# Attention pipeline on the tensor engine: earlier output transpose in another PSUM bank, full-width transposes of the row maxima, and a reordered vector-engine prologue

A Trainium2 kernel in raw Bass, reviewed for correctness before it was run.

## The reference

~~~python
import numpy as np
import jax
import jax.numpy as jnp
def _softmax(x, axis=-1):
    return jax.nn.softmax(x, axis=axis)
def _gelu(x):
    return jax.nn.gelu(x, approximate=True)
def _silu(x):
    return jax.nn.silu(x)
def _sigmoid(x):
    return jax.nn.sigmoid(x)
def _layernorm(x, axis=-1, eps=1e-05):
    m = jnp.mean(x, axis=axis, keepdims=True)
    v = jnp.var(x, axis=axis, keepdims=True)
    return (x - m) / jnp.sqrt(v + eps)
def _scatter_add(tgt, idx, src, axis=0):
    return tgt.at[idx].add(src)
def _segment_sum(src, seg, n):
    return jax.ops.segment_sum(src, seg, n)
kernel_name = 'mk_xattn_ffn_d1_seqx_r8_ae4e09'
def setup_inputs(seed: int=0):
    np.random.seed(seed)
    _w = jnp.asarray
    def _rec_inputs():
        import jax
        import jax.numpy as jnp
        _rk = jax.random.key(seed)
        x = 7.22e-05 + 1 * jax.random.normal(jax.random.fold_in(_rk, 1), (8, 128, 128), jnp.float32)
        _lenS = 128 - jax.random.randint(jax.random.fold_in(_rk, 7), (8,), 0, max(1, 128 // 4) + 1, jnp.int32)
        _lenS2 = 128 - jax.random.randint(jax.random.fold_in(_rk, 8), (8,), 0, max(1, 128 // 4) + 1, jnp.int32)
        _ctx_1024P = jax.random.normal(jax.random.fold_in(_rk, 11), (8, 16, 128), jnp.float32)
        _ctx_1024c = jax.random.dirichlet(jax.random.fold_in(_rk, 511), 0.3 * jnp.ones((16,), jnp.float32), (8, 128))
        _ctx_1024t = jnp.einsum('bsk,bkd->bsd', _ctx_1024c, _ctx_1024P)
        _ctx_1024t = _ctx_1024t * jax.lax.rsqrt(jnp.mean(jnp.square(_ctx_1024t)) + 1e-12) * 0.953939
        ctx_1024 = 4.13588e-05 + 0.999923 * (_ctx_1024t + 0.3 * jax.random.normal(jax.random.fold_in(_rk, 611), (8, 128, 128), jnp.float32))
        return (x, ctx_1024)
    x, ctx_1024 = _rec_inputs()
    def _L0_xattn_setup():
        import jax, jax.numpy as jnp
        import numpy as np
        N_HEAD = 16
        D_MODEL = 128
        D_K = D_MODEL // N_HEAD
        key = jax.random.key(seed)
        ks = jax.random.split(key, 11)
        B, S = (4, 256)
        s = 1.0 / np.sqrt(D_MODEL)
        return {'q': jax.random.normal(ks[0], (B, S, D_MODEL), jnp.float32), 'k': jax.random.normal(ks[1], (B, S, D_MODEL), jnp.float32), 'v': jax.random.normal(ks[2], (B, S, D_MODEL), jnp.float32), 'wq': jax.random.normal(ks[3], (D_MODEL, D_MODEL), jnp.float32) * s, 'bq': jax.random.normal(ks[4], (D_MODEL,), jnp.float32) * s, 'wk': jax.random.normal(ks[5], (D_MODEL, D_MODEL), jnp.float32) * s, 'bk': jax.random.normal(ks[6], (D_MODEL,), jnp.float32) * s, 'wv': jax.random.normal(ks[7], (D_MODEL, D_MODEL), jnp.float32) * s, 'bv': jax.random.normal(ks[8], (D_MODEL,), jnp.float32) * s, 'wo': jax.random.normal(ks[9], (D_MODEL, D_MODEL), jnp.float32) * s, 'bo': jax.random.normal(ks[10], (D_MODEL,), jnp.float32) * s}
    _L0_xattn_all = _L0_xattn_setup()
    _L0_xattn_in = {k: v for k, v in _L0_xattn_all.items() if k in ('wq', 'bq', 'wk', 'bk', 'wv', 'bv', 'wo', 'bo')}
    del _L0_xattn_all
    def _L0_ffn_setup():
        import jax, jax.numpy as jnp
        import numpy as np
        E = 32
        K = 4
        H = 128
        F = 128
        LIMIT = 7.0
        ALPHA = 1.702
        EPS = 1e-05
        def _rmsnorm(x, scale):
            t = x * jax.lax.rsqrt(jnp.mean(x * x, axis=-1, keepdims=True) + EPS)
            return t * scale
        def _swiglu(h):
            glu = jnp.minimum(h[..., ::2], LIMIT)
            lin = jnp.clip(h[..., 1::2], -LIMIT, LIMIT)
            return glu * jax.nn.sigmoid(ALPHA * glu) * (lin + 1.0)
        key = jax.random.key(seed)
        ks = jax.random.split(key, 8)
        B, S = (1, 128)
        x = jax.random.normal(ks[0], (B, S, H), dtype=jnp.float32)
        norm_scale = jnp.ones((H,), dtype=jnp.float32)
        gate_w = jax.random.normal(ks[1], (E, H), dtype=jnp.float32) * 0.02
        gate_b = jnp.zeros((E,), dtype=jnp.float32)
        w1 = jax.random.normal(ks[2], (E, 2 * F, H), dtype=jnp.float32) * 0.02
        b1 = jnp.zeros((E, 2 * F), dtype=jnp.float32)
        w2 = jax.random.normal(ks[3], (E, H, F), dtype=jnp.float32) * 0.02
        b2 = jnp.zeros((E, H), dtype=jnp.float32)
        return {'x': x, 'norm_scale': norm_scale, 'gate_w': gate_w, 'gate_b': gate_b, 'w1': w1, 'b1': b1, 'w2': w2, 'b2': b2}
    _L0_ffn_all = _L0_ffn_setup()
    _L0_ffn_in = {k: v for k, v in _L0_ffn_all.items() if k in ('norm_scale', 'gate_w', 'gate_b', 'w1', 'b1', 'w2', 'b2')}
    del _L0_ffn_all
    return {'x': x, 'ctx_1024': ctx_1024, 'L0_xattn_wq': _L0_xattn_in['wq'], 'L0_xattn_bq': _L0_xattn_in['bq'], 'L0_xattn_wk': _L0_xattn_in['wk'], 'L0_xattn_bk': _L0_xattn_in['bk'], 'L0_xattn_wv': _L0_xattn_in['wv'], 'L0_xattn_bv': _L0_xattn_in['bv'], 'L0_xattn_wo': _L0_xattn_in['wo'], 'L0_xattn_bo': _L0_xattn_in['bo'], 'L0_ffn_norm_scale': _L0_ffn_in['norm_scale'], 'L0_ffn_gate_w': _L0_ffn_in['gate_w'], 'L0_ffn_gate_b': _L0_ffn_in['gate_b'], 'L0_ffn_w1': _L0_ffn_in['w1'], 'L0_ffn_b1': _L0_ffn_in['b1'], 'L0_ffn_w2': _L0_ffn_in['w2'], 'L0_ffn_b2': _L0_ffn_in['b2']}
def reference(x, ctx_1024, L0_xattn_wq, L0_xattn_bq, L0_xattn_wk, L0_xattn_bk, L0_xattn_wv, L0_xattn_bv, L0_xattn_wo, L0_xattn_bo, L0_ffn_norm_scale, L0_ffn_gate_w, L0_ffn_gate_b, L0_ffn_w1, L0_ffn_b1, L0_ffn_w2, L0_ffn_b2):
    import jax
    import jax.numpy as jnp
    def _L0_xattn_ref(q, k, v, wq, bq, wk, bk, wv, bv, wo, bo):
        import jax, jax.numpy as jnp
        import numpy as np
        N_HEAD = 16
        D_MODEL = 128
        D_K = D_MODEL // N_HEAD
        B, S, _ = q.shape
        def proj(x, w, b):
            y = x @ w.T + b
            return y.reshape(B, -1, N_HEAD, D_K).transpose(0, 2, 1, 3)
        qh = proj(q, wq, bq)
        kh = proj(k, wk, bk)
        vh = proj(v, wv, bv)
        scale = jnp.sqrt(jnp.float32(D_K))
        scores = jnp.einsum('bhsd,bhtd->bhst', qh, kh) / scale
        attn = jax.nn.softmax(scores, axis=-1)
        out = jnp.einsum('bhst,bhtd->bhsd', attn, vh)
        out = out.transpose(0, 2, 1, 3).reshape(B, S, D_MODEL)
        return out @ wo.T + bo
    def _L0_ffn_ref(x, norm_scale, gate_w, gate_b, w1, b1, w2, b2):
        import jax, jax.numpy as jnp
        import numpy as np
        E = 32
        K = 4
        H = 128
        F = 128
        LIMIT = 7.0
        ALPHA = 1.702
        EPS = 1e-05
        def _rmsnorm(x, scale):
            t = x * jax.lax.rsqrt(jnp.mean(x * x, axis=-1, keepdims=True) + EPS)
            return t * scale
        def _swiglu(h):
            glu = jnp.minimum(h[..., ::2], LIMIT)
            lin = jnp.clip(h[..., 1::2], -LIMIT, LIMIT)
            return glu * jax.nn.sigmoid(ALPHA * glu) * (lin + 1.0)
        B, S, _ = x.shape
        t = _rmsnorm(x, norm_scale)
        g = t @ gate_w.T + gate_b
        tf = t.reshape(-1, H)
        gf = g.reshape(-1, E)
        T = tf.shape[0]
        vals, idx = jax.lax.top_k(gf, K)
        w = jax.nn.softmax(vals, axis=-1)
        combine = jnp.zeros((T, E), dtype=tf.dtype).at[jnp.arange(T)[:, None], idx].add(w)
        h1 = jnp.einsum('th,efh->tef', tf, w1) + b1
        h = _swiglu(h1)
        hw = h * combine[:, :, None]
        out = jnp.einsum('tef,ehf->th', hw, w2) + combine @ b2
        return x + out.reshape(B, S, H)
    x = x + _L0_xattn_ref(_layernorm(x, axis=-1), ctx_1024, ctx_1024, L0_xattn_wq, L0_xattn_bq, L0_xattn_wk, L0_xattn_bk, L0_xattn_wv, L0_xattn_bv, L0_xattn_wo, L0_xattn_bo)
    x = x + _L0_ffn_ref(_layernorm(x, axis=-1), L0_ffn_norm_scale, L0_ffn_gate_w, L0_ffn_gate_b, L0_ffn_w1, L0_ffn_b1, L0_ffn_w2, L0_ffn_b2)
    return x
_drawn_inputs = setup_inputs
def setup_inputs(seed=0):
    import zlib
    import numpy as np
    out = dict(_drawn_inputs(seed))
    spreads = {'L0_ffn_norm_scale': (1.0, 0.6),
     'L0_ffn_gate_b': (0.0, 0.46),
     'L0_ffn_b1': (0.0, 0.8),
     'L0_ffn_b2': (0.0, 0.336)}
    factors = {'L0_xattn_bq': 2.918, 'L0_xattn_bk': 8.0, 'L0_ffn_w1': 8.0, 'L0_ffn_w2': 7.645}
    for name, (base, spread) in spreads.items():
        noise = np.random.default_rng([zlib.crc32(name.encode()), seed]).standard_normal(out[name].shape)
        drawn = base * np.exp(spread * noise) if base else spread * noise
        out[name] = jnp.asarray(drawn.astype(out[name].dtype))
    for name, factor in factors.items():
        out[name] = (out[name] * factor).astype(out[name].dtype)
    return out
~~~

## The kernel before

This version passed the check below.

Parts that the change does not touch are left out, as marked.

~~~python
from contextlib import ExitStack
import numpy as np
import concourse.bass as bass
from concourse import mybir
F32 = mybir.dt.float32
BF16 = mybir.dt.bfloat16
I32 = mybir.dt.int32
U32 = mybir.dt.uint32
ALU = mybir.AluOpType
ACT = mybir.ActivationFunctionType
AX = mybir.AxisListType
P = 128
B = 8
D = 128
H = 16
DK = D // H
G = 4
HP = H // 2
E = 32
K = 4
FF = 128
TOK = B * P
C = 64
UNITS = 64
TILES = 48
PAIRS = TILES // 2
FIRST = E
SINGLES = E // 2
DOUBLE = UNITS - TILES
WB = 8
PE_ROWS = (1, 3, 5, 7)
U = 4
ITEMS = [(0,), (1,)] + [(2 * q, 2 * q + 1) for q in range(1, PAIRS)]
START = 3
BEFORE = [sum(map(len, ITEMS[:i])) for i in range(len(ITEMS) + 1)]
PARTS = ((0, 1), (1, 4), (4, 8))
ROW = D + 4
LIMIT = 7.0
ROUND = 3.0 * 2.0 ** 22
ALPHA = 1.702
EPS = 1e-5
C_ID, C_TRI, C_IOTA, C_BASE, C_CODE, C_P, C_DUMMY = 0, 128, 256, 288, 320, 352, 353
C_PAIR = C_DUMMY + TILES
C_NEXT, C_HALF, C_PART, C_MASK = C_PAIR + 1, C_PAIR + 2, C_PAIR + 3, C_PAIR + 4
C_BQ, C_BK, C_BV, C_END = C_MASK + 4, C_MASK + 8, C_MASK + 9, C_MASK + 11
C_BQF = C_MASK + 10
GH = H // G
SLOTS = 3
SUMMED = B - 3
# ... lines 50 to 78 left out
def build(nc, x, ctxT, wqkvT, woT, bo, scale, gateT, gate_b, w12T, b12, blank, consts, out):
    ctx = ExitStack()
    def sb(name, shape, dt=F32):
        return ctx.enter_context(nc.sbuf_tensor(name, shape, dt))
    def sem(name):
        return ctx.enter_context(nc.semaphore(name))
    with ctx:
        routed = nc.dram_tensor("routed", (E * TOK, ROW), F32, kind="Internal").ap()
        returned = nc.dram_tensor("returned", (K * TOK + C * E + TILES * P, D), F32, kind="Internal").ap()
# ... lines 88 to 174 left out
        a_i = sb("a_i", [UNITS, 1])
        m_i = sb("m_i", [UNITS, 1])
        r0_i = sb("r0_i", [UNITS, 1])
        diag = sb("diag", [UNITS, 4, UNITS])
        tab = sb("tab", [1, 2, UNITS], I32)
        inv = sb("inv", [P, 3, TILES])
        aside = sb("aside", [P, TILES])
        xt = sb("xt", [P, TILES, ROW])
        xtT = sb("xtT", [P, 2, 2, P])
        glu = sb("glu", [P, 2, 2, FF])
        lin = sb("lin", [P, 2, 2, FF])
        sg = sb("sg", [P, 2, 2, FF])
        gs = sb("gs", [P, 2, 2, FF])
        hid = sb("hid", [P, 2, 2, FF])
        hidT = sb("hidT", [P, 2, 2, P])
        dest_all = sb("dest_all", [P, TILES], U32)
        fin = w12_sb[:, :, :].rearrange("p e c -> p (e c)")[:, 0:B * K * D].rearrange("p (b k d) -> p b k d", b=B, k=K)
        acc = y_all
        y_slots = [pT[:, i // 2, 1, 2 * (i % 2):2 * (i % 2) + 2, :] for i in range(U)]
        scores = [ctx.enter_context(nc.psum_tensor(f"scores{i}", [P, 1024], F32)) for i in range(2)]
        bank = [scores[0][:, 0:512], scores[0][:, 512:1024], scores[1][:, 0:512], scores[1][:, 512:1024]]
        bank += [ctx.enter_context(nc.psum_tensor(f"bank{i}", [P, 512], F32))[:, :] for i in range(4, 8)]
        mT_ps = [bank[4][:, 0:P], bank[6][:, 0:P]]
        v_ps = bank[7][:, 0:2 * D].rearrange("p (r d) -> p r d", r=2)
        onT_ps = bank[6][:, P:2 * P]
        wo_ps = bank[5][:, P:P + D]
        tT_ps = bank[5][:, 2 * P:3 * P]
        g_ps = bank[5][:, 3 * P:3 * P + E]
        rank_ps = bank[6][:, 2 * P:2 * P + E]
        bo_ps = bank[5][:, 0:P]
        tT_late = bank[1][:, 0:P]
        g_late = bank[0][:, 0:E]
        cst_ld = sem("cst_ld")
        qa_mm = sem("qa_mm")
        qb_mm = sem("qb_mm")
        kT_mm = sem("kT_mm")
        v_mm = sem("v_mm")
        qa_done = sem("qa_done")
        qb_done = sem("qb_done")
        kT_done = sem("kT_done")
        max_done = [sem("max_done0"), sem("max_done1")]
        split_done = [sem("split_done0"), sem("split_done1")]
        bo_mm = sem("bo_mm")
        bo_done = sem("bo_done")
        mT_mm = [sem("mT_mm0"), sem("mT_mm1")]
        mT_done = [sem("mT_done0"), sem("mT_done1")]
        rows_done = sem("rows_done")
        wqkv_ld = sem("wqkv_ld")
        ln_ld = sem("ln_ld")
# ... lines 224 to 337 left out
        def weighted_sum(engine, bs):
            engine.wait_ge(w_done, 1)
            engine.wait_ge(xr_done, B)
            for k in range(K):
                for b in bs:
# ... lines 343 to 346 left out
                    engine.scalar_tensor_tensor(out=acc[:, b, :], in0=fin[:, b, k, :], scalar=w_all[:, b, k:k + 1],
                                                in1=acc[:, b, :] if k else xr[:, b, :],
                                                op0=ALU.mult, op1=ALU.add).then_inc(acc_done[b], 1)
        @block.sync
        def _(sp):
# ... lines 352 to 402 left out
        def _(pool):
            pool.memset(half_neg[:, :], -0.5).then_inc(pool_set, 1)
            pool.memset(v_ext[:, :, :, :], 0.0).then_inc(pool_set, 1)
            pool.memset(mx[:, :, :], 0.0).then_inc(pool_set, 1)
            pool.memset(rows[:, :, :, D:ROW], 0.0).then_inc(pool_set, 1)
            pool.memset(bias_tab[:, :], 0.0).then_inc(btab_set, 1)
# ... lines 409 to 420 left out
            root_one(1)
            pool.wait_ge(cst_ld, 16)
            pool.tensor_scalar(m_sum[:, :], cst[:, C_BASE:C_BASE + E], 1.0 / P, None, ALU.mult).then_inc(msum_done, 1)
            pool.tensor_scalar(less_base[:, :], cst[:, C_BASE:C_BASE + E], -1.0 / P, None, ALU.mult).then_inc(msum_done, 1)
            pool.tensor_scalar(oh_first[:, :], cst[:, C_IOTA:C_IOTA + E], cst[:, C_PART:C_PART + 1], None,
                               ALU.is_equal).then_inc(btab_set, 1)
            for i in range(3):
                pool.wait_ge(x_ld[i], 16)
# ... lines 429 to 460 left out
            def write_codes(r):
                if r >= SLOTS:
                    pool.wait_ge(sent[r % SLOTS], 16 * K * (r // SLOTS))
                pool.sem_inc(pool_turn, 1)
                pool.tensor_copy(rows[:, r % SLOTS, :, D], cst[:, C_CODE + K * r:C_CODE + K * (r + 1)]).then_inc(code_set, 1)
            def add_counts(r):
                pool.wait_ge(rank_mm, r + 1)
# ... lines 468 to 502 left out
        def _(act):
            act.dma_start(wqkv_sb[:, :], wqkvT).then_inc(wqkv_ld, 16)
            act.dma_start(cst[:, :], consts).then_inc(cst_ld, 16)
            ctx_rows = ctxT.rearrange("i (b t) -> i b t", b=B)
            act.dma_start(cT_all[:, 1:4, :], ctx_rows[:, 1:4]).then_inc(c_ld[1], 16)
            act.dma_start(bo_sb[:, :], bo.to_broadcast([P, D])).then_inc(ln_ld, 16)
            act.dma_start(sc_sb[:, :], scale.to_broadcast([P, D])).then_inc(ln_ld, 16)
            act.dma_start(gb_sb[:, :], gate_b.to_broadcast([P, E])).then_inc(ln_ld, 16)
            def copy(dst, src):
                return act.activation(dst, src, ACT.Copy)
            def by_row(src):
                return src.rearrange("p (b s) -> p b s", s=P)
            def take_y(i, src):
                lo, hi = PARTS[i]
                act.wait_ge(yT_mm, i + 1)
                copy(yT_all[:, lo:hi, :], by_row(src)).then_inc(yT_done, 1)
            def take_q(src):
                act.wait_ge(qa_mm, 1)
                for j in range(GH // 2):
                    act.activation(qm[:, 4:8, j, :], by_row(src), ACT.Identity, bias=cst[:, C_BQ + j:C_BQ + j + 1],
                                   scale=cst[:, C_MASK + j:C_MASK + j + 1]).then_inc(qa_done, 1)
            def take_k(i, src):
                lo, hi = PARTS[i]
                act.wait_ge(kT_mm, i + 1)
                act.activation(kT_sb[:, lo:hi, :], by_row(src), ACT.Identity,
                               bias=cst[:, C_BK:C_BK + 1]).then_inc(kT_done, 1)
            def take_v(r):
                act.wait_ge(v_mm, max(r + 1, 2))
                copy(v_ext[:, r % 2, :, 0:DK], v_ps[:, r % 2, :].rearrange("p (h d) -> p h d", h=H)).then_inc(v_done, 1)
            def round_bias(i):
# ... lines 533 to 539 left out
                copy(bias_tab[0:n, :], src).then_inc(btab_part, 1)
            def exp_half(half, r):
                act.wait_ge(st_mm[half], r + 1)
                act.activation(pT[:, half, :, :, :], scores[half][:, :].rearrange("p (j i s) -> p j i s", j=2, i=HP // 2),
                               ACT.Exp, scale=float(DK) ** -0.5).then_inc(exp_done[half], 1)
            take_y(0, bank[0][:, 0:P])
            act.wait_ge(cst_ld, 16)
            take_k(0, bank[4][:, 0:P])
            def take_x2(c):
# ... lines 549 to 556 left out
            def take_on(c):
                act.wait_ge(onT_mm, c + 1)
                copy(onT[:, :], onT_ps).then_inc(onT_done, 1)
            def take_o(b):
                act.wait_ge(pv_mm, b + 1)
# ... lines 562 to 565 left out
            for s in range(B):
# ... lines 567 to 571 left out
                if b >= 0:
                    exp_half(1, b)
                act.wait_ge(mT_mm[0], a + 1)
                copy(mT_sb[0:64, :], mT_ps[0][0:64, :]).then_inc(mT_done[0], 1)
                if s == 0:
                    take_k(1, bank[6][:, P:4 * P])
# ... lines 578 to 588 left out
                if c >= 1:
                    take_t(c, tT_ps)
                act.wait_ge(mT_mm[1], a + 1)
                copy(mT_sb[64:128, :], mT_ps[1][64:128, :]).then_inc(mT_done[1], 1)
                if s == 0:
                    take_k(2, bank[7])
# ... lines 595 to 677 left out
        def _(pe):
            def busy(k, b=7):
                for _ in range(k):
                    pe.matmul(bank[b], ones_bf[:, :], ones_bf[:, None, :].to_broadcast([P, 4, P]), start=True, stop=True)
            pe.wait_ge(const_set, 1)
            busy(9)
            def turn_y(i, dst):
# ... lines 685 to 689 left out
            def project_k(i, dst):
                lo, hi = PARTS[i]
                pe.wait_ge(c_ld[i], 16)
                pe.matmul(dst, wqkv_sb[:, D:2 * D], cT_all[:, lo:hi, :], start=True, stop=True).then_inc(kT_mm, 1)
            def project_q(i, dst):
                lo, hi = PARTS[i]
                pe.wait_ge(yT_done, i + 1)
                return pe.matmul(dst, wqkv_sb[:, 0:D], yT_all[:, lo:hi, :], start=True, stop=True)
            def project_v(r):
                pe.matmul(v_ps[:, r % 2, :], cT_all[:, r, :], wqkv_sb[:, 2 * D:3 * D], start=True, stop=True).then_inc(v_mm, 1)
            def group(g):
                return slice(32 * g, 32 * g + 32)
# ... lines 702 to 706 left out
            def shifted(g, r, j):
                return pe.matmul(bank[g][:, j * P:(j + 1) * P], kT_sb[group(g), r, :], qm[group(g), r, j, :],
                                 start=False, stop=True)
            def scores_block(half, row_plain, row_shifted):
                mine, other = (2 * half, 2 * half + 1), (2 - 2 * half, 3 - 2 * half)
                def shifts(j):
# ... lines 713 to 715 left out
                def products(j):
                    if row_shifted is not None:
                        for g in other:
                            ins = shifted(g, row_shifted, j)
                        if j == GH - 1:
                            ins.then_inc(st_mm[1 - half], 1)
                def plains(j):
                    if row_plain is not None:
                        for g in mine:
                            ins = plain(g, row_plain, j)
                        if j == GH - 1:
                            ins.then_inc(s_mm[half], 1)
                shifts(0)
                products(0)
                shifts(1)
                plains(0)
                plains(1)
                products(1)
                plains(2)
                shifts(2)
                plains(3)
                products(2)
                shifts(3)
                products(3)
            def weigh_values(half, par):
                for g in range(2):
                    for j in range(GH):
                        ins = pe.matmul(bank[7][32 * j:32 * j + 32, (2 * half + g) * P:(2 * half + g + 1) * P],
                                        v_ext[:, par, GH * (2 * half + g) + j, :], pT[:, half, g, j, :], start=True, stop=True)
                return ins
            def turn_max(half, r):
                pe.wait_ge(split_done[half], r + 1)
                pe.matmul(mT_ps[half][64 * half:64 * half + 64, :], mx[:, 2 * half:2 * half + 2, :], id_bf[:, :],
                          start=True, stop=True).then_inc(mT_mm[half], 1)
            def turn_on(c):
                pe.wait_ge(on_done, c + 1)
                pe.transpose(onT_ps, on[:, :], ident).then_inc(onT_mm, 1)
            def project_o(c):
                pe.wait_ge(xbo_done, c + 1)
                pe.matmul(wo_ps, ident, xbo[:, c, :], start=True, stop=False)
                pe.wait_ge(onT_done, c + 1)
                pe.matmul(wo_ps, onT[:, :], wo_sb[:, :], start=False, stop=True).then_inc(wo_mm, 1)
            def rank(e):
                pe.wait_ge(m_done, e + 1)
                pe.wait_ge(msum_done, min(e, SUMMED) + 2)
                pe.matmul(rank_ps, tri_bf[:, :], counts_of(e), start=True, stop=False)
                for late in range(SUMMED, e):
                    pe.matmul(rank_ps, ones_bf[:, :], counts_of(late), start=False, stop=False)
                pe.matmul(rank_ps, ones_bf[:, :], m_sum[:, :], start=False, stop=True).then_inc(rank_mm, 1)
            def turn_o(b):
                pe.wait_ge(oT_done, b + 1)
                for g in range(G):
                    ins = pe.transpose(bank[4][:, g * P:(g + 1) * P], oT[:, g, :], ident)
                ins.then_inc(o_mm, 1)
            def turn_t(c, dst):
                pe.wait_ge(tmp_done, c + 1)
                pe.transpose(dst, tmp[:, :], ident).then_inc(tT_mm, 1)
            def gate(c, dst):
                pe.wait_ge(tT_done, c + 1)
                pe.matmul(dst, tT[:, :], gate_sb[:, :], start=True, stop=True).then_inc(gate_mm, 1)
            pe.wait_ge(wqkv_ld, 16)
            project_k(0, bank[4][:, 0:P])
            pe.wait_ge(cst_ld, 16)
            turn_y(0, bank[0])
            busy(1)
            project_q(0, bank[2][:, 0:P]).then_inc(qb_mm, 1)
            busy(2)
            for s in range(B):
# ... lines 784 to 788 left out
                    pe.wait_ge(kT_done, 2)
                    pe.wait_ge(qb_done, 4)
                if s == 4:
                    pe.wait_ge(qa_done, 2)
                    pe.wait_ge(qb_done, 8)
                if b >= 0:
                    pe.wait_ge(exp_done[0], b + 1)
                    pe.wait_ge(mT_done[1], b + 1)
                scores_block(0, a, b if b >= 0 else None)
                if s == 0:
                    scores_block(1, 0, None)
                    turn_y(1, bank[5])
                    project_k(1, bank[6][:, P:4 * P])
                    project_v(0)
                    project_v(1)
                    pe.wait_ge(const_set, 4)
                    turn_max(0, 0)
                    project_q(1, bank[5][:, 0:3 * P]).then_inc(qb_mm, 1)
                if s == 1:
                    pe.wait_ge(const_set, 5)
                    pe.wait_ge(wo_ld, 32)
                    pe.matmul(bo_ps, cst[:, C_BV:C_BV + 1].to_broadcast([P, P]), wo_sb[:, :],
                              start=True, stop=True).then_inc(bo_mm, 1)
                    pe.wait_ge(kT_done, 3)
                if c >= 0:
                    turn_on(c)
                if b >= 0:
                    if b >= 1:
                        pe.wait_ge(oT_done, b)
                    pe.wait_ge(v_done, b + 2 if b + 2 < B else B)
                    weigh_values(0, b % 2)
                if c >= 0:
                    if c >= 1:
                        pe.wait_ge(g_done, c)
                        project_o(c)
                if s >= 1:
                    turn_max(0, a)
                if b >= 0:
                    pe.wait_ge(exp_done[1], b + 1)
                    weigh_values(1, b % 2).then_inc(pv_mm, 1)
                if e >= 0:
                    rank(e)
                pe.wait_ge(mT_done[0], a + 1)
                scores_block(1, a if s else None, a)
                if s == 0:
                    pe.wait_ge(kT_done, 2)
                    turn_max(1, 0)
                    pe.wait_ge(v_done, 2)
                    project_k(2, bank[7])
                else:
                    if s == 1:
                        pe.wait_ge(bo_done, 1)
                        turn_y(2, bank[5])
                    if c == 0:
                        pe.wait_ge(qa_done, 2)
                        pe.wait_ge(qb_done, 8)
                        project_o(0)
                    turn_o(b)
                    if a < B - 1:
                        project_v(a + 1)
                    if c >= 1:
                        pe.wait_ge(x2_done, c + 1)
                        turn_t(c, tT_ps)
                    if e >= 0:
                        pe.wait_ge(plhot_done, e + 1)
                    turn_max(1, a)
                    if s == 1:
                        project_q(2, bank[5]).then_inc(qa_mm, 1)
                    if c == 0:
                        pe.wait_ge(x2_done, 1)
                        turn_t(c, tT_ps)
                    if c >= 0:
                        gate(c, g_ps)
            pe.wait_ge(exp_done[0], B)
            pe.wait_ge(mT_done[1], B)
            turn_on(B - 2)
            scores_block(0, None, B - 1)
            pe.wait_ge(onT_done, B - 1)
            rank(B - 3)
            pe.wait_ge(g_done, B - 2)
            project_o(B - 2)
            pe.wait_ge(oT_done, B - 1)
            weigh_values(0, (B - 1) % 2)
            pe.wait_ge(exp_done[1], B)
            weigh_values(1, (B - 1) % 2).then_inc(pv_mm, 1)
            turn_t(B - 2, tT_late)
            busy(1, 3)
            turn_o(B - 1)
            gate(B - 2, g_late)
            busy(2, 3)
            pe.wait_ge(plhot_done, B - 2)
            turn_on(B - 1)
            pe.wait_ge(x2_done, B - 1)
            busy(2, 3)
            project_o(B - 1)
            rank(B - 2)
            busy(3, 3)
            turn_t(B - 1, tT_late)
            busy(2, 3)
            pe.wait_ge(g_done, B - 1)
# ... lines 889 to 893 left out
            for late in range(SUMMED, B):
                pe.matmul(bank[7][0:UNITS, 0:E], ones_bf[:, 0:UNITS], counts_of(late), start=False, stop=False)
            pe.matmul(bank[7][0:UNITS, 0:E], ones_bf[:, 0:UNITS], less_base[:, :], start=False, stop=True).then_inc(cnt_mm, 1)
            pe.wait_ge(plan_step, 2)
            busy(9)
            pe.wait_ge(diag_done, 1)
            pe.wait_ge(plhot_done, B)
            pe.matmul(bank[6][:, 0:4 * UNITS], ones_f[0:UNITS, :], diag[:, :, :], start=True, stop=True).then_inc(plan_mm, 1)
            def turn_rows(i):
                q = ITEMS[i][0] // 2
# ... lines 904 to 925 left out
            def pstep(i):
# ... lines 927 to 945 left out
                if i >= 1:
# ... lines 947 to 955 left out
                    for h in range(len(ITEMS[i - 1])):
                        pe.transpose(bank[6 + h][:, 0:P], hid[:, 1 - par, h, :], ident).then_inc(hidT_mm, 1)
                    if START <= i < len(ITEMS) - 1:
                        pe.wait_ge(xtT_done, i)
# ... lines 960 to 995 left out
        def _(dve):
            dve.memset(ones_bf[:, :], 1.0).then_inc(const_set, 1)
            dve.memset(ones_f[:, :], 1.0).then_inc(const_set, 1)
            def stats(lo, hi):
                for b in range(lo, hi):
                    dve.bn_stats(st1[:, b, :], x_sb[:, b, :]).then_inc(st1_done, 1)
            def variance(lo, hi):
                for b in range(lo, hi):
                    dve.wait_ge(st1_done, b + 1)
                    dve.bn_aggr(mv1[:, b, :], st1[:, b, :]).then_inc(mv1_done, 1)
                dve.wait_ge(mv1_done, hi)
                dve.tensor_scalar(ve1[:, lo:hi], mv1[:, lo:hi, 1], EPS, None, ALU.add).then_inc(ve1_done, 1)
            def normalise(i):
                dve.wait_ge(rs1_done, i + 1)
                for b in range(*PARTS[i]):
                    dve.tensor_scalar(y_all[:, b, :], x_sb[:, b, :], mv1[:, b, 0:1], rs1[:, b:b + 1],
                                      ALU.subtract, ALU.mult).then_inc(y_done, 1)
            def take_q(r, src, js):
                shape = [P, js.stop - js.start, P]
                dve.scalar_tensor_tensor(out=qm[:, r, js, :], in0=src[:, None, :].to_broadcast(shape),
                                         scalar=cst[:, C_BQF:C_BQF + 1],
                                         in1=cst[:, C_MASK + js.start:C_MASK + js.stop, None].to_broadcast(shape),
                                         op0=ALU.add, op1=ALU.mult).then_inc(qb_done, 1)
            dve.wait_ge(x_ld[0], 16)
            stats(0, 1)
            variance(0, 1)
            normalise(0)
            dve.wait_ge(x_ld[1], 16)
            stats(1, 4)
            variance(1, 4)
            dve.wait_ge(cst_ld, 16)
            dve.wait_ge(qb_mm, 1)
            take_q(0, bank[2][:, 0:P], slice(0, GH))
            normalise(1)
            dve.tensor_copy(id_bf[:, :], ident).then_inc(const_set, 1)
            dve.tensor_scalar(sel[:, :, :], cst[:, C_IOTA:C_IOTA + GH, None].to_broadcast([P, GH, P]),
                              cst[:, C_PAIR:C_PAIR + 1], -1.0, ALU.is_equal, ALU.mult).then_inc(const_set, 1)
            def row_max(half, r):
                mine = slice(2 * half, 2 * half + 2)
                dve.wait_ge(s_mm[half], r + 1)
                if r >= 1:
                    dve.wait_ge(mT_mm[half], r)
                dve.tensor_reduce(mx_words[:, mine, 0:GH], scores[half][:, :].rearrange("p (g j t) -> p g j t", g=2, j=GH),
                                  AX.X, ALU.max).then_inc(max_done[half], 1)
                dve.wait_ge(max_done[half], r + 1)
                dve.tensor_tensor(mx_parts[:, mine, 0:GH, 0], mx_words[:, mine, 0:GH], mx_parts[:, mine, 0:GH, 1],
                                  ALU.subtract).then_inc(split_done[half], 1)
            def row_counts(e):
                dve.wait_ge(hot_done, e + 1)
                if e <= SUMMED:
                    dve.wait_ge(msum_done, e + 2)
                with nc.allow_low_precision(reason="sums of at most four zeros and ones are exact"):
                    dve.tensor_reduce(counts_of(e), hot[:, :, :].rearrange("p k e -> p e k"), AX.X,
                                      ALU.add).then_inc(m_done, 1)
            def row_stats(c):
                dve.wait_ge(wo_mm, c + 1)
                dve.bn_stats(st2[:, :], wo_ps).then_inc(st2_done, 1)
                dve.wait_ge(st2_done, c + 1)
                if c >= 1:
                    dve.wait_ge(ve2_done, c)
                dve.bn_aggr(mv2[:, :], st2[:, :]).then_inc(mv2_done, 1)
                if c >= B - 2:
                    dve.wait_ge(mv2_done, c + 1)
                    dve.wait_ge(rs2_done, c)
                    dve.tensor_scalar(ve2[:, :], mv2[:, 1:2], 1.0 + EPS, EPS * EPS, ALU.mult, ALU.add).then_inc(ve2_done, 1)
            def row_scaled(c):
                dve.wait_ge(mv2_done, c + 1)
# ... lines 1063 to 1065 left out
                dve.scalar_tensor_tensor(out=tmp[:, :], in0=wo_ps, scalar=mv2[:, 0:1],
                                         in1=sc_sb[:, :], op0=ALU.subtract, op1=ALU.mult).then_inc(tmp_done, 1)
            def row_places(e):
                dve.wait_ge(rank_mm, e + 1)
                dve.tensor_tensor(pl_hot[:, :, :], hot[:, :, :], rank_ps[:, None, :].to_broadcast([P, K, E]),
                                  ALU.mult).then_inc(plhot_done, 1)
                dve.wait_ge(plhot_done, e + 1)
                if e >= SLOTS:
# ... lines 1074 to 1076 left out
            def row_values(b):
                o16 = bank[4].rearrange("p (h d) -> p h d", h=H)
                dve.wait_ge(o_mm, b + 1)
                dve.reciprocal(rden[:, :, :], o16[:, :, DK:DK + 1]).then_inc(rden_done, 1)
                dve.wait_ge(rden_done, b + 1)
                if b >= 1:
                    dve.wait_ge(onT_mm, b)
                dve.tensor_tensor(on[:, :].rearrange("p (h d) -> p h d", h=H), o16[:, :, 0:DK],
                                  rden[:, :, :].to_broadcast([P, H, DK]), ALU.mult).then_inc(on_done, 1)
            def row_choice(c, src):
                dve.wait_ge(gate_mm, c + 1)
                dve.wait_ge(rs2_done, c + 1)
                dve.scalar_tensor_tensor(out=g_sb[:, :], in0=src, scalar=rs2[:, 0:1], in1=gb_sb[:, :],
                                         op0=ALU.mult, op1=ALU.add).then_inc(g_done, 1)
                dve.wait_ge(g_done, c + 1)
                dve.sem_inc(dve_turn, 1)
                dve.max(top[:, c, :], g_sb[:, :]).then_inc(top_done, 1)
                dve.wait_ge(top_done, c + 1)
                dve.max_index(topi[:, :], top[:, c, :], g_sb[:, :]).then_inc(topi_done, 1)
                dve.wait_ge(topi_done, c + 1)
                dve.tensor_tensor(hot[:, :, :], cst[:, None, C_IOTA:C_IOTA + E].to_broadcast([P, K, E]),
                                  topi[:, 0:K, None].to_broadcast([P, K, E]), ALU.is_equal).then_inc(hot_done, 1)
            dve.wait_ge(pool_set, 4)
            for s in range(B):
                a, b, c, e = s, s - 1, s - 2, s - 3
                row_max(0, a)
                if s == 1:
                    dve.wait_ge(bo_mm, 1)
                    dve.wait_ge(ln_ld, 48)
                    dve.tensor_tensor(bo_full[:, :], bo_ps, bo_sb[:, :], ALU.add).then_inc(bo_done, 1)
                    normalise(2)
                if s == 2:
                    dve.wait_ge(qa_done, 2)
                    for r in range(4, 8):
                        take_q(r, bank[5][:, (r - 4) * P:(r - 3) * P], slice(GH // 2, GH))
                if e >= 0:
                    row_counts(e)
                if c >= 1:
                    row_stats(c)
                    row_scaled(c)
                if e >= 0:
                    row_places(e)
                row_max(1, a)
                if c == 0:
                    row_stats(c)
                    row_scaled(c)
                if s == 0:
                    dve.wait_ge(qb_mm, 2)
                    for r in range(1, 4):
                        take_q(r, bank[5][:, (r - 1) * P:r * P], slice(0, GH))
                    dve.wait_ge(x_ld[2], 16)
                    stats(4, 8)
                    variance(4, 8)
                    dve.tensor_copy(tri_bf[:, :], cst[:, C_TRI:C_TRI + P]).then_inc(const_set, 1)
                    dve.memset(ones_e[:, :], 1.0).then_inc(const_set, 1)
                if b >= 0:
                    row_values(b)
# ... lines 1134 to 1158 left out
            dve.wait_ge(plan_step, 4)
            dve.tensor_tensor_scan(incl[:, :], ones_e[:, :], nt[:, :], 0.0, ALU.mult, ALU.add).then_inc(plan_step, 1)
            dve.wait_ge(plan_step, 5)
            dve.tensor_tensor(excl[:, :], incl[:, :], nt[:, :], ALU.subtract).then_inc(plan_step, 1)
            dve.tensor_scalar(past[:, :], incl[:, :], cst[0:UNITS, C_P:C_P + 1], None, ALU.is_le).then_inc(plan_step, 1)
            dve.wait_ge(plan_step, 7)
            dve.tensor_reduce(ecol[:, :], past[:, :], AX.X, ALU.add).then_inc(plan_step, 1)
# ... lines 1166 to 1168 left out
            dve.tensor_scalar(e_hot[:, :], cst[0:UNITS, C_IOTA:C_IOTA + E], plan[:, 0:1], None,
                              ALU.is_equal).then_inc(plan_step, 1)
            dve.wait_ge(plan_step, 10)
            dve.tensor_tensor_reduce(out=junk[:, 0, :], in0=e_hot[:, :], in1=excl[:, :], scale=1.0, scalar=0.0,
                                     op0=ALU.mult, op1=ALU.add, accum_out=base_i[:, :]).then_inc(plan_step, 1)
            dve.tensor_tensor_reduce(out=junk[:, 1, :], in0=e_hot[:, :], in1=cnt[:, :], scale=1.0, scalar=0.0,
                                     op0=ALU.mult, op1=ALU.add, accum_out=cnt_i[:, :]).then_inc(plan_step, 1)
            dve.wait_ge(plan_step, 12)
            dve.tensor_scalar(a_i[:, :], base_i[:, :], cst[0:UNITS, C_NEXT:C_NEXT + 1], -float(C), ALU.subtract,
                              ALU.mult).then_inc(plan_step, 1)
            dve.tensor_scalar(m_i[:, :], cnt_i[:, :], -float(C), 0.0, ALU.add, ALU.max).then_inc(plan_step, 1)
            dve.wait_ge(plan_step, 14)
            dve.tensor_tensor(r0_i[:, :], a_i[:, :], m_i[:, :], ALU.min).then_inc(plan_step, 1)
            dve.wait_ge(plan_step, 15)
            dve.scalar_tensor_tensor(out=plan[:, 1:2], in0=plan[:, 0:1], scalar=float(TOK), in1=r0_i[:, :],
                                     op0=ALU.mult, op1=ALU.add).then_inc(plan_step, 1)
            dve.tensor_tensor(plan[:, 2:3], a_i[:, :], r0_i[:, :], ALU.subtract).then_inc(plan_step, 1)
            dve.tensor_tensor(plan[:, 3:4], cnt_i[:, :], r0_i[:, :], ALU.subtract).then_inc(plan_step, 1)
            dve.wait_ge(plan_step, 18)
            dve.tensor_tensor(diag[:, :, :], cst[0:UNITS, None, C_ID:C_ID + UNITS].to_broadcast([UNITS, 4, UNITS]),
                              plan[:, :, None].to_broadcast([UNITS, 4, UNITS]), ALU.mult).then_inc(diag_done, 1)
            dve.wait_ge(plan_mm, 1)
            tab_flat = tab[:, :, :].rearrange("p a i -> p (a i)")
            known = UNITS + FIRST
            dve.tensor_copy(tab_flat[:, 0:known], bank[6][0:1, 0:known]).then_inc(tab_done, 1)
            dve.tensor_scalar(oh_unit[:, :], bank[6][:, 0:UNITS], cst[:, C_PART:C_PART + 1], None,
                              ALU.is_equal).then_inc(inv_done, 1)
            fours = tab_flat[:, known:2 * UNITS].rearrange("p (d i) -> p d i", i=4)
            for a in range(2):
# ... lines 1198 to 1200 left out
            for part, units in ((slice(0, C), slice(0, TILES)), (slice(C, P), slice(TILES, UNITS))):
                low, high = (bank[6][part, a * UNITS:(a + 1) * UNITS][:, units] for a in (2, 3))
                n = units.stop - units.start
                dve.tensor_scalar(inv[part, 0, 0:n], low, cst[part, C_HALF:C_HALF + 1], None, ALU.is_gt).then_inc(inv_done, 1)
                dve.tensor_scalar(inv[part, 1, 0:n], high, cst[part, C_HALF:C_HALF + 1], None,
                                  ALU.is_le).then_inc(inv_done, 1)
# ... lines 1207 to 1211 left out
            dve.wait_ge(btab_set, 3)
            dve.tensor_tensor(aside[0:C, :], inv[0:C, 2, :], cst[0:C, C_DUMMY:C_DUMMY + TILES], ALU.mult).then_inc(aside_done, 1)
            dve.tensor_tensor(aside[C:P, FIRST:TILES], inv[C:P, 2, 0:DOUBLE], cst[C:P, C_DUMMY + FIRST:C_DUMMY + TILES],
                              ALU.mult).then_inc(aside_done, 1)
            dve.wait_ge(aside_done, 2)
            dve.wait_ge(x2_done, B)
# ... lines 1218 to 1229 left out
            dve.tensor_tensor(w_all[:, :, :], ew[:, :, :], rsw[:, :, None].to_broadcast([P, B, K]),
                              ALU.mult).then_inc(w_done, 1)
            def pstep(i):
                par, n, t = i % 2, len(ITEMS[i]), ITEMS[i][0]
# ... lines 1234 to 1240 left out
                dve.wait_ge(sg_done, i + 1)
                dve.tensor_tensor(gs[mine], glu[mine], sg[mine], ALU.mult).then_inc(gs_done, 1)
                dve.wait_ge(gs_done, i + 1)
                if i >= 2:
                    dve.wait_ge(hidT_mm, BEFORE[i - 1])
                dve.scalar_tensor_tensor(out=hid[mine], in0=lin[mine], scalar=1.0, in1=gs[mine],
                                         op0=ALU.add, op1=ALU.mult).then_inc(hid_done, 1)
            def residual(b):
                if b == 0:
                    dve.wait_ge(rs3_done, 1)
                    dve.tensor_scalar(a3[:, :], rs3[:, :], 1.0, None, ALU.add).then_inc(a3_done, 1)
                    dve.tensor_tensor(c3[:, :], mv3[:, :, 0], rs3[:, :], ALU.mult).then_inc(a3_done, 1)
                    dve.wait_ge(a3_done, 2)
                dve.tensor_scalar(xr[:, b, :], x2[:, b, :], a3[:, b:b + 1], c3[:, b:b + 1],
                                  ALU.mult, ALU.subtract).then_inc(xr_done, 1)
            for i in range(len(ITEMS)):
                pstep(i)
# ... lines 1258 to 1262 left out
def kernel(x, ctx_1024, L0_xattn_wq, L0_xattn_bq, L0_xattn_wk, L0_xattn_bk, L0_xattn_wv, L0_xattn_bv,
# ... lines 1264 to 1270 left out
    arrays = {
# ... lines 1272 to 1279 left out
        "b12": np.tile(np.concatenate([b1, b2], axis=1), (3, 1)),
# ... lines 1281 to 1285 left out
    args = {k: nc.dram_tensor(f"in_{k}", v.shape, mybir.dt.from_np(v.dtype), kind="ExternalInput").ap()
            for k, v in arrays.items()}
    out = nc.dram_tensor("out_0", (TOK, D), F32, kind="ExternalOutput").ap()
# ... lines 1289 to 1292 left out
~~~

## The change

The change shortens the critical path of the pipelined attention loop. The transpose of the normalised attention output (`turn_on`) moves from the start of an iteration to the end of the one before, and its PSUM target moves from bank 6 to bank 4. From row 1 on, the transposes of the row maxima use all 128 columns of `mx` as stationary operand, and the readers still take only their own half. On the vector engine, the constants and the first query block come before the second batch of layer-norm statistics, and `normalise(1)` runs after the first `row_max`.

~~~diff
--- before.py
+++ after.py
@@ -195,9 +195,9 @@
         bank = [scores[0][:, 0:512], scores[0][:, 512:1024], scores[1][:, 0:512], scores[1][:, 512:1024]]
         bank += [ctx.enter_context(nc.psum_tensor(f"bank{i}", [P, 512], F32))[:, :] for i in range(4, 8)]
         mT_ps = [bank[4][:, 0:P], bank[6][:, 0:P]]
         v_ps = bank[7][:, 0:2 * D].rearrange("p (r d) -> p r d", r=2)
-        onT_ps = bank[6][:, P:2 * P]
+        onT_ps = bank[4][:, P:2 * P]
         wo_ps = bank[5][:, P:P + D]
         tT_ps = bank[5][:, 2 * P:3 * P]
         g_ps = bank[5][:, 3 * P:3 * P + E]
         rank_ps = bank[6][:, 2 * P:2 * P + E]
@@ -744,10 +744,13 @@
                                         v_ext[:, par, GH * (2 * half + g) + j, :], pT[:, half, g, j, :], start=True, stop=True)
                 return ins
             def turn_max(half, r):
                 pe.wait_ge(split_done[half], r + 1)
-                pe.matmul(mT_ps[half][64 * half:64 * half + 64, :], mx[:, 2 * half:2 * half + 2, :], id_bf[:, :],
-                          start=True, stop=True).then_inc(mT_mm[half], 1)
+                if r == 0:
+                    pe.matmul(mT_ps[half][64 * half:64 * half + 64, :], mx[:, 2 * half:2 * half + 2, :], id_bf[:, :],
+                              start=True, stop=True).then_inc(mT_mm[half], 1)
+                else:
+                    pe.matmul(mT_ps[half], mx[:, :, :], id_bf[:, :], start=True, stop=True).then_inc(mT_mm[half], 1)
             def turn_on(c):
                 pe.wait_ge(on_done, c + 1)
                 pe.transpose(onT_ps, on[:, :], ident).then_inc(onT_mm, 1)
             def project_o(c):
@@ -809,10 +812,8 @@
                     pe.wait_ge(wo_ld, 32)
                     pe.matmul(bo_ps, cst[:, C_BV:C_BV + 1].to_broadcast([P, P]), wo_sb[:, :],
                               start=True, stop=True).then_inc(bo_mm, 1)
                     pe.wait_ge(kT_done, 3)
-                if c >= 0:
-                    turn_on(c)
                 if b >= 0:
                     if b >= 1:
                         pe.wait_ge(oT_done, b)
                     pe.wait_ge(v_done, b + 2 if b + 2 < B else B)
@@ -820,8 +821,10 @@
                 if c >= 0:
                     if c >= 1:
                         pe.wait_ge(g_done, c)
                         project_o(c)
+                if c == 0:
+                    pe.wait_ge(onT_done, 1)
                 if s >= 1:
                     turn_max(0, a)
                 if b >= 0:
                     pe.wait_ge(exp_done[1], b + 1)
@@ -858,11 +861,11 @@
                         pe.wait_ge(x2_done, 1)
                         turn_t(c, tT_ps)
                     if c >= 0:
                         gate(c, g_ps)
+                    turn_on(b)
             pe.wait_ge(exp_done[0], B)
             pe.wait_ge(mT_done[1], B)
-            turn_on(B - 2)
             scores_block(0, None, B - 1)
             pe.wait_ge(onT_done, B - 1)
             rank(B - 3)
             pe.wait_ge(g_done, B - 2)
@@ -1019,18 +1022,17 @@
             dve.wait_ge(x_ld[0], 16)
             stats(0, 1)
             variance(0, 1)
             normalise(0)
+            dve.wait_ge(cst_ld, 16)
+            dve.tensor_copy(id_bf[:, :], ident).then_inc(const_set, 1)
+            dve.tensor_scalar(sel[:, :, :], cst[:, C_IOTA:C_IOTA + GH, None].to_broadcast([P, GH, P]),
+                              cst[:, C_PAIR:C_PAIR + 1], -1.0, ALU.is_equal, ALU.mult).then_inc(const_set, 1)
+            dve.wait_ge(qb_mm, 1)
+            take_q(0, bank[2][:, 0:P], slice(0, GH))
             dve.wait_ge(x_ld[1], 16)
             stats(1, 4)
             variance(1, 4)
-            dve.wait_ge(cst_ld, 16)
-            dve.wait_ge(qb_mm, 1)
-            take_q(0, bank[2][:, 0:P], slice(0, GH))
-            normalise(1)
-            dve.tensor_copy(id_bf[:, :], ident).then_inc(const_set, 1)
-            dve.tensor_scalar(sel[:, :, :], cst[:, C_IOTA:C_IOTA + GH, None].to_broadcast([P, GH, P]),
-                              cst[:, C_PAIR:C_PAIR + 1], -1.0, ALU.is_equal, ALU.mult).then_inc(const_set, 1)
             def row_max(half, r):
                 mine = slice(2 * half, 2 * half + 2)
                 dve.wait_ge(s_mm[half], r + 1)
                 if r >= 1:
@@ -1099,8 +1101,10 @@
             dve.wait_ge(pool_set, 4)
             for s in range(B):
                 a, b, c, e = s, s - 1, s - 2, s - 3
                 row_max(0, a)
+                if s == 0:
+                    normalise(1)
                 if s == 1:
                     dve.wait_ge(bo_mm, 1)
                     dve.wait_ge(ln_ld, 48)
                     dve.tensor_tensor(bo_full[:, :], bo_ps, bo_sb[:, :], ALU.add).then_inc(bo_done, 1)
~~~

## The check

The check is the build for the chip, then a run in the instruction-level simulator with its race detector on. The run must end, and the outputs must be finite and agree with the reference within bounds. The ways it can end:

A. it passes
B. a data race: two accesses to the same memory (SBUF, PSUM or DRAM) that nothing orders, a PSUM bank conflict among them
C. a semaphore race: a wait that different increments can meet, or an increment or clear that is not ordered with a wait and can change what the wait sees
D. deadlock or hang: instructions wait on each other for ever, whether the build finds the cycle, the simulator stops, or the run times out
E. NaN or inf turns up in an output or on the way
F. wrong values: finite, but they differ from the reference by more than the check allows
G. a read of memory that was never written or still holds another tile's data, or an access out of bounds
H. the build refuses the kernel: no space, an operand or instruction that the hardware rules do not allow, or a check of the builder such as low-precision accumulation
I. the chip stops the program with an error

## The review, before the run

**Full-width `turn_max` and `mx`.** This carries the most risk, because each call now also reads the half of `mx` that DVE fills for the other groups.

- `turn_max(0, a)` reads half 1 of row a-1. PE already waited for `split_done[1]` ≥ a in `turn_max(1, a-1)`. The next writer, `row_max(1, a)`, waits for `s_mm[1]` ≥ a+1.
- For a ≥ 1 that increment comes from `scores_block(1, a, a)`, which PE issues after `turn_max(0, a)`. Matmuls complete in program order, so the read is over.
- `turn_max(1, a)` reads half 0 of row a, covered by `split_done[0]` ≥ a+1. Its next writer waits for `s_mm[0]` ≥ a+2, which comes from the next iteration's `scores_block(0, ...)`.
- Row 0 is the exception, since `scores_block(1, 0, None)` runs before `turn_max(0, 0)`. The `if r == 0` branch keeps the half read there.
- Pool clears all of `mx`, and DVE waits `pool_set` 4. PE never sees raw low words between reduce and split, so no stray NaN patterns.
- ACT still copies only `mT_ps[0][0:64, :]` and `mT_ps[1][64:128, :]`, so the extra rows have no effect on values.

**Bank 4.** It now holds mT half 0, `turn_o` and `onT_ps`. One iteration s ≥ 1 in PE order:

- `turn_max(0, a)` needs ACT's read of the previous `onT_ps` finished. For c ≥ 1, `project_o(c)` waits `onT_done` c+1 just before. For c = 0 the new `pe.wait_ge(onT_done, 1)` does it. At s = 1 nothing was written to `onT_ps` yet.
- `turn_o(b)` follows `pe.wait_ge(mT_done[0], a + 1)`, so ACT has left the bank.
- `turn_on(b)` waits `on_done` b+1, the last DVE read of `o16`.
- In the tail, `pe.wait_ge(onT_done, B - 1)` precedes `turn_o(B - 1)`, and `project_o(B - 1)` waits for the last copy.
- The early key projection in bank 4 is read by `take_k(0)`, whose result the first scores need.

**Bank 6.** `turn_max(1, a)` now writes all four quadrants. The rank reader is covered by `plhot_done` e+1, the key projection by `kT_done` 2, and ACT's earlier mT read by `mT_done[1]` b+1. The rank accumulation group is closed before `turn_max` sets `start`.

**`on` and `onT`.** `row_values(b)` waits `onT_mm` b, set by `turn_on(b-1)` one iteration earlier. `take_on(c)` overwrites `onT` after `turn_on(c)`; `project_o(c-1)` is earlier in that same PE iteration, also for c-1 = 0 in s = 2. Calls: b = 0..6 in the loop plus B-1 in the tail, eight in all; the tail's `turn_on(B - 2)` is removed.

**Deadlock.** `turn_on(b)` waits for `row_values(b)`. That needs `turn_o(b)`, `row_max(1, a)`, `wo_mm` and `rank_mm`, all issued earlier on PE. The new wait at c = 0 needs ACT to run `take_on(0)` before it waits `mT_mm[0]` ≥ 3. For c ≥ 1 the old code already required that order. The ACT lines for it are omitted; `take_on(c)` guarded by c ≥ 0 fits there. This is the place that deserves the least trust.

**DVE prologue.** `const_set` still counts ones_bf, ones_f, id_bf, sel, tri_bf, ones_e in that order, so PE's waits for 1, 4 and 5 keep their meaning. `cst_ld` now precedes every read of `cst`. `take_q(0)` needs only `qb_mm` 1, which depends on `normalise(0)`. `row_max(0, 0)` needs only row 0, while `turn_y(1)` comes after both first score blocks, so placing `normalise(1)` between them closes no cycle. `rs1_done` 2 depends on `variance(1, 4)`, issued before the loop.

**Shapes.** `mx[:, :, :]` gives 128 columns (two groups gave 64), the output is [128, 128] fp32 within one bank, and `bank[4][:, P:2P]` is in range.

Chances: A 87%, B 5%, C 1%, D 4%, E 0.5%, F 1%, G 0.5%, H 0.5%, I 0.5%.

Forecast: A.

## The result

The version passed the check. It also gave the right result on a Trainium2 chip.

## An earlier try

An earlier version of this change failed with a data race:

~~~text
PsumBankConflict: PSUM bank conflict (core 0): PE WRITE(bank6) and the earlier Activation READ(bank6) both use PSUM bank 6, partitions 64-95, and nothing orders them: the earlier instruction is Activation instruction #23 and engine PE is only synchronized with Activation instructions through #22. Two engines may not access one 2048-byte PSUM bank within the same 32-partition quadrant at the same time, reads included and whether or not their bytes overlap (here partitions 64-127 on Activation and 0-127 on PE): the bank is one single-ported RAM per partition and the hardware does not arbitrate. On trn2 the NEFF runs to completion and NRT reports TRAINIUM_NC_ERROR_TYPE_PSUM_COLLISION (NRT_EXEC_COMPLETED_WITH_ERR, code 1004), a colliding read can return corrupted data and a colliding Activation or DVE write is mostly dropped; measured for every pairing of a PE write, an Activation read or write and a DVE read or write in one block, clean across quadrants and across banks. Order the two with a semaphore wait, or put them on different banks. (neuron-cc's scheduler fences such pairs, in a pass concourse does not run; Tile serializes the accesses to each PSUM bank.)
[cut]
~~~

From that version to this one:

~~~diff
--- before.py
+++ after.py
@@ -190,19 +190,19 @@
         dest_all = sb("dest_all", [P, TILES], U32)
         fin = w12_sb[:, :, :].rearrange("p e c -> p (e c)")[:, 0:B * K * D].rearrange("p (b k d) -> p b k d", b=B, k=K)
         acc = y_all
         y_slots = [pT[:, i // 2, 1, 2 * (i % 2):2 * (i % 2) + 2, :] for i in range(U)]
         scores = [ctx.enter_context(nc.psum_tensor(f"scores{i}", [P, 1024], F32)) for i in range(2)]
         bank = [scores[0][:, 0:512], scores[0][:, 512:1024], scores[1][:, 0:512], scores[1][:, 512:1024]]
         bank += [ctx.enter_context(nc.psum_tensor(f"bank{i}", [P, 512], F32))[:, :] for i in range(4, 8)]
         mT_ps = [bank[4][:, 0:P], bank[6][:, 0:P]]
         v_ps = bank[7][:, 0:2 * D].rearrange("p (r d) -> p r d", r=2)
-        onT_ps = bank[6][:, P:2 * P]
+        onT_ps = bank[4][:, P:2 * P]
         wo_ps = bank[5][:, P:P + D]
         tT_ps = bank[5][:, 2 * P:3 * P]
         g_ps = bank[5][:, 3 * P:3 * P + E]
         rank_ps = bank[6][:, 2 * P:2 * P + E]
         bo_ps = bank[5][:, 0:P]
         tT_late = bank[1][:, 0:P]
         g_late = bank[0][:, 0:E]
         cst_ld = sem("cst_ld")
         qa_mm = sem("qa_mm")
@@ -816,18 +816,20 @@
                 if b >= 0:
                     if b >= 1:
                         pe.wait_ge(oT_done, b)
                     pe.wait_ge(v_done, b + 2 if b + 2 < B else B)
                     weigh_values(0, b % 2)
                 if c >= 0:
                     if c >= 1:
                         pe.wait_ge(g_done, c)
                         project_o(c)
+                if c == 0:
+                    pe.wait_ge(onT_done, 1)
                 if s >= 1:
                     turn_max(0, a)
                 if b >= 0:
                     pe.wait_ge(exp_done[1], b + 1)
                     weigh_values(1, b % 2).then_inc(pv_mm, 1)
                 if e >= 0:
                     rank(e)
                 pe.wait_ge(mT_done[0], a + 1)
                 scores_block(1, a if s else None, a)
~~~

## Which parts matter

Each of these was run through the same check:

- the change without its part at lines 748 to 749 (from `pe.matmul(mT_ps[half][64 * half:64 * half + 64, :], mx[:, 2 * half:2 *`) of the kernel before: passed the check
- the change without its part at lines 1023 to 1023 (from `dve.wait_ge(x_ld[1], 16)`) of the kernel before: deadlocked ("DeadlockException: Deadlock detected! / simulate(): machine quiescent with 56 timeline(s) still parked — deadlock: /   core 0 I-1083: parked on SemWait { wait: SyncWait { sync_type: semaphore, id: 142, ant_name: Some("yT_mm"), wait_mode: sem_ge_imm, wait_value: Some(2), wait_reg: None }, receive_overhead_ns: 8 }")
- the change without its part at lines 1026 to 1103 (from `dve.wait_ge(cst_ld, 16)`) of the kernel before: failed with a data race ("PsumBankConflict: PSUM bank conflict (core 0): DVE READ(scores1) and the earlier PE WRITE(scores1) both use PSUM bank 2, partitions 0-31, and nothing orders them: the earlier instruction is PE instruction #30 and engine DVE is only synchronized with PE instructions through #13. Two engines may not access one 2048-byte PSUM bank within the same 32-partition quadrant at the same time, reads included and whether or not their bytes overlap (here partitions 0-127 on PE and 0-127 on DVE): the bank is one single-ported RAM per partition and the hardware does no")

## Why

The riskiest move is `turn_on`. It used to stand early in the PE iteration, after `pe.wait_ge(mT_done[1], b + 1)`. Now `turn_on(b)` closes the iteration, behind `turn_max(1, a)`, and before PE waits for ACT's copy of that result.

The earlier try shows what this does if `onT_ps` stays in bank 6. The report names an ACT read of bank 6 on partitions 64-127 and a PE write on 0-127 that nothing orders. The read fits `copy(mT_sb[64:128, :], mT_ps[1][64:128, :])`. By elimination the write is `turn_on(b)`: `turn_max(1, a)` and `rank(e)` both follow the `mT_done[1]` wait on all earlier copies. The trip cannot be counted out, since ACT lines are left out.

In bank 4 the same place is covered:
- ACT's copy of `mT_ps[0]` is over, by `pe.wait_ge(mT_done[0], a + 1)` ahead of `scores_block(1, ...)`.
- DVE's last read of `o16` is over, by `pe.wait_ge(on_done, c + 1)` inside `turn_on`.

Bank 4 brings a new neighbour. The next iteration's `turn_max(0, a)` writes it while ACT may still copy `onT_ps`. For c >= 1, `project_o(c)` waits `onT_done` c + 1 first. `project_o(0)` runs only after `turn_max(0, 2)`, so c = 0 gets its own `pe.wait_ge(onT_done, 1)`. At s = 1 no `turn_on` has run before `turn_max(0, 1)`. In the tail, `pe.wait_ge(onT_done, B - 1)` precedes `turn_o(B - 1)`. Bank 4 without the c = 0 wait: not run. An ACT order in the lines left out might cover it through `exp_done[0]`.

Full-width `turn_max` also reads the other half of `mx`.
- `turn_max(0, a)` reads half 1 of row a - 1. Its next writer, `row_max(1, a)`, waits for `s_mm[1]`, which PE raises later.
- `turn_max(1, a)` reads half 0 of row a. Its next writer waits for `s_mm[0]` from the next iteration.
- Row 0 keeps the half form, because `scores_block(1, 0, None)` runs before `turn_max(0, 0)` and may release the DVE write of half 1. Full width at row 0: not run.
- The run with the old half-width `turn_max` passed, so correctness does not rest on this part.

The DVE prologue holds as a matched move; both runs that split it failed.
- Without the insertion at line 1023, `take_q(0)` and the writes of `id_bf` and `sel` are gone. The reported wait is `yT_mm` for 2, which fits `take_y(1)` on ACT. Its holder is PE's `turn_y(1, bank[5])`, which stands in trip s = 0 after both first score blocks. `turn_y(1)` needs `normalise(1)`, which on DVE stands behind `row_max(0, 0)`. That waits for the first block's `s_mm[0]`, and the block needs the query from the missing `take_q(0)`. The PE wait itself is presumably in the lines left out.
- Without the part from 1026 on, the old lines remain beside the new, so `take_q(0)` runs twice. The first run may release PE into `scores_block(1, 0, None)`, which writes `scores1`. The second run reads `bank[2]`, the start of `scores1`, ordered only by `qb_mm` 1. That fits the reported conflict in bank 2.

With the whole change, `take_q(0)` runs once. `const_set` keeps its order of six increments, so the waits for 4 and 5 still mean `id_bf` with `sel`, and `tri_bf`. Behind `row_max(0, 0)`, `normalise(1)` needs the first score block, and `turn_y(1)` comes after that block on PE.

No run isolates the removal of the early `turn_on(c)` and the tail's `turn_on(B - 2)`. Nor is any timing shown.

## On a chip

The result states that this version also gave the right output on a Trainium2 chip, so that question is closed as far as that run goes; its time and the number of repeats are not shown. The Trainium skill's page "PSUM — Partial Sum Buffer" says that reads near the edge of a collision can be wrong without an error, so the ordering by semaphores, and not one clean run, is what carries the claim.

## The review in hindsight

The review was right. The step that decided it was the walk through bank 4 in PE order: `mT_done[0]` before `turn_o(b)`, `on_done` inside `turn_on(b)`, then `onT_done` before the next `turn_max(0, a)`, with c = 0 picked out as the trip that `project_o(c)` does not cover. It also saw why `turn_max` needs the row 0 branch, and that `normalise(1)` closes no cycle.

Its order of risk is open to question. It opened with "This carries the most risk" for the full-width `turn_max`; that part passed here, and the run with the half-width form says only that correctness does not rest on it. The place that had failed in an earlier try was the new position of `turn_on(b)`.

The review checked the new bank but never asked why bank 6 had to be given up. Setting the new position against `pe.wait_ge(mT_done[1], b + 1)`, which comes only in the next iteration, shows that bank 6 would have collided with ACT's copy. That comparison would have put the bank move first.

Its least trusted place, the ACT order behind the c = 0 wait, was a fair choice: those lines are left out, and no run isolates that wait.

## What to carry to other kernels

When an instruction moves earlier in a pipelined loop, list the waits it used to stand behind and check each for its PSUM bank and partition quadrants, not only for its own columns. The earlier try collided in bank 6 although its two tiles occupied different columns. When the target goes to another bank, repeat the check for that bank's earlier accesses and for its next writer, and treat the first trip separately if the covering wait sits in a conditional call. When producers are moved within a stream, insertion and deletion belong together: here one without the other gave a deadlock and a bank conflict.
